# A change to a kernel

A Trainium2 kernel in raw Bass. Each change is traced through the code before it is run; then its result is given, and at the end why.

## The inputs

The reference program's inputs, by name, type and shape:

~~~text
x: float32 [32, 128, 128]
ctx_1024: float32 [32, 77, 128]
L0_xattn_Wq: float32 [128, 128]
L0_xattn_bq: float32 [128]
L0_xattn_Wk: float32 [128, 128]
L0_xattn_bk: float32 [128]
L0_xattn_Wv: float32 [128, 128]
L0_xattn_bv: float32 [128]
L0_xattn_Wo: float32 [128, 128]
L0_xattn_bo: float32 [128]
L0_ffn_Wg: float32 [8, 128]
L0_ffn_W1: float32 [8, 256, 128]
L0_ffn_b1: float32 [8, 256]
L0_ffn_W2: float32 [8, 256, 128]
L0_ffn_b2: float32 [8, 256]
L0_ffn_W3: float32 [8, 128, 256]
L0_ffn_b3: float32 [8, 128]
L1_xattn_Wq: float32 [128, 128]
L1_xattn_bq: float32 [128]
L1_xattn_Wk: float32 [128, 128]
L1_xattn_bk: float32 [128]
L1_xattn_Wv: float32 [128, 128]
L1_xattn_bv: float32 [128]
L1_xattn_Wp: float32 [128, 128]
L1_xattn_bp: float32 [128]
L1_ffn_rW: float32 [128, 8]
L1_ffn_rb: float32 [8]
L1_ffn_W1: float32 [8, 128, 512]
L1_ffn_b1: float32 [8, 512]
L1_ffn_W2: float32 [8, 512, 128]
L1_ffn_b2: float32 [8, 128]
L1_ffn_sW1: float32 [2, 128, 512]
L1_ffn_sb1: float32 [2, 512]
L1_ffn_sW2: float32 [2, 512, 128]
L1_ffn_sb2: float32 [2, 128]
~~~

## The kernel

This version passes the check below. Parts that the changes do not touch are left out, as marked.

~~~python
import numpy as np
import concourse.bass as bass
from concourse import mybir
from contextlib import ExitStack
F32 = mybir.dt.float32
F32R = mybir.dt.float32r
BF16 = mybir.dt.bfloat16
F16 = mybir.dt.float16
I32 = mybir.dt.int32
ALU = mybir.AluOpType
ACT = mybir.ActivationFunctionType
AX = mybir.AxisListType
P = 128
NT = 32
NK = 77
H = 16
DH = P // H
HG = 4
NG = H // HG
E = 8
TOPK = 2
NSH = 2
NPAIR = NT * TOPK
BLK = 256
NB = (NPAIR * P + E * (BLK - 1)) // BLK
F0, F1 = 256, 512
UP = 512
# ... lines 28 to 32 left out
WSC = NSH * B1 + NSH * NC1 + NSH
WMAX = max(W0C, W1C)
NWB = 5
NXR = 8
AHEAD = NXR - 2
NYB = 4
NQ = -(-2 * NB // NYB)
ROW = P + 2
NTOK = NT * P
PITCH = NTOK + BLK
ND = NB - TOPK * NTOK // BLK
NPAD = E + ND
GT = 4
NGRP = NT // GT
CT = GT
NCH = NT // CT
NPS = CT * TOPK
HALF = H // 2
SPAN = HALF * NK
NCK = -(-SPAN // P)
VB = 2 * 6 * 32
V_STAGE = 2 * GT * VB
KVC = P + 2 * H
NC1S = NSH * (F1 // P)
SCALE = float(1.0 / np.sqrt(np.float32(DH)))
EPS = 1e-5
BIG = 3.0e38
K_ID = 0
K_TRI = K_ID + P
K_PAIR = K_TRI + P
K_SAME = K_PAIR + P
K_BD = K_SAME + P
K_H16 = K_BD + P
K_H4 = K_H16 + H
K_REV = K_H4 + HG
K_LT = K_REV + E
K_LE = K_LT + E * E
K_TILE = K_LE + E * E
K_BASE = K_TILE + NB
K_N = K_BASE + E
D_X = GT * 6 * 32
D_N = D_X + GT * P
# ... lines 75 to 92 left out
def chunk_of(b):
    return b % 3 + 2 * (b // 3)
# ... lines 95 to 103 left out
NVP = len(value_pieces())
NVA = 4
NEARLY = 3
U_LAST = NGRP - 1
SETS = ((0, 3), (3, 5), (5, NGRP))
# ... lines 109 to 121 left out
def after(eng, sem, count):
    if isinstance(count, int) and count <= 0:
        return
    eng.wait_ge(sem, count)
def live(n):
    return 0 <= n < NGRP
W_K0 = 4
W_Q0 = W_K0 + P
W_HEAD = W_Q0 + P
# ... lines 131 to 138 left out
W_N = W_R1 + E
def build(nc, a, out):
    ctx = ExitStack()
    with ctx:
        sems = {}
        def S(name):
            if name not in sems:
                sems[name] = ctx.enter_context(nc.semaphore(name))
            return sems[name]
        def sb(name, shape, dt=F32):
            return ctx.enter_context(nc.sbuf_tensor(name, shape, dt))
# ... lines 150 to 155 left out
        sb2 = sb("sb2", [P, 1])
        cst = sb("cst", [P, K_N])
        wa = sb("wa", [P, W_N])
        wq0, wk0, wv0, wo0 = (wa[:, i:i + P] for i in (W_Q0, W_K0, W_V0, W_O0))
# ... lines 160 to 168 left out
        ones_row = sb("ones_row", [1, P])
        ident = cst[:, K_ID:K_TRI]
        kvm_all = sb("kvm_all", [P, NT * KVC])
        wide = [sb(f"wide{g}", [P, 512]) for g in range(NG)]
# ... lines 173 to 244 left out
        pairs = [ctx.enter_context(nc.psum_tensor(f"pair{i}", [P, 1024], F32)) for i in range(4)]
        bank = [p[:, i * 512:(i + 1) * 512] for p in pairs for i in range(2)]
        nums = pairs[1][:].rearrange("p (t c) -> p t c", t=GT)
        xs_dram = [nc.dram_tensor(f"xs_sorted{l}", (E * PITCH + ND * BLK, ROW), F32).ap() for l in range(2)]
        y_dram = [nc.dram_tensor(f"y_tok{l}", (TOPK * NTOK + NPAD * BLK, P), F32).ap() for l in range(2)]
        block = ctx.enter_context(nc.Block())
        def vm(u, t):
            at = (GT * (u % 2) + t) * VB
            return w_all[:, at:at + VB]
        def vm_count(n):
            return 16 * (NVP * n - NVA) if n > 0 else 0
        def value_stage(u):
            at = V_STAGE + u % 2 * GT * P
            return w_all[0:NK, at:at + GT * P]
        def kvm(g):
            return kvm_all[:, g * GT * KVC:(g + 1) * GT * KVC].rearrange("p (t c) -> p t c", t=GT)
        def unit_columns(n):
            return (3, NCK - 3)[n % 2] * P
        def rdx_bank(u):
            return 7 if u == U_LAST else 6
        def proj_bank(u):
            return 5 if u == U_LAST else 6
        def kept_bank(u):
            return 5 if u == U_LAST else 6
        def logit_bank(u):
            return 7 if u == U_LAST else 6
        def rank_bank(l):
            return bank[6 + l]
        def chunk(w, c, n):
            return w[:, c * n:(c + 1) * n]
        @block.sync
        def _(sp):
            def inputs(t0, t1, name):
                sp.dma_start(x_sb[:, t0:t1, :], a["x"][t0:t1].rearrange("b s d -> s b d")).then_inc(S(name), 16)
            def row(i, n, name):
                sp.dma_start(bias[:, i, :], a[n].partition_broadcast(P)).then_inc(S(name), 16)
            def contexts(t0, t1, name):
                sp.dma_start(ctx_all[:, t0 * NK:t1 * NK].rearrange("d (t k) -> d t k", k=NK),
                             a["ctxT"][t0:t1].rearrange("t d k -> d t k")).then_inc(S(name), 16)
# ... lines 284 to 287 left out
            def values(u):
                sp.wait_ge(S("v_kept"), u + 1)
                after(sp, S("pvn_done"), GT * (u - 1))
                at = GT * (u % 2) * VB
                blocks = w_all[:, at:at + GT * VB].rearrange("p (x c) -> p x c", c=VB // 2)
                stage = value_stage(u).rearrange("k (x c) -> k x c", c=P // 2)
                for h, k0, k1, r0, col in value_pieces()[0:NVP if u else NVP - NVA]:
                    sp.dma_start(blocks[r0:r0 + k1 - k0, :, col:col + DH], stage[k0:k1, :, h * DH:(h + 1) * DH])\
                        .then_inc(S("vm_ready"), 16)
# ... lines 297 to 313 left out
                def block_weights(u):
                    after(sp, S("y_sum"), u - NWB + 1)
                    b = u - l * NB
                    e = sp.value_load(e_i[0:1, 0, b:b + 1], min_val=0, max_val=E - 1)
                    sp.dma_start(w_blk[u % NWB][:, 0:wc], wsrc[bass.ds(e, 1)].rearrange("o p c -> p (o c)"))\
                        .then_inc(S(f"w_in{u % NWB}"), 16)
# ... lines 320 to 330 left out
                def tail_rows(k):
                    r = sp.value_load(tail_i[0:1, k:k + 1], min_val=0, max_val=(E - 1) * PITCH + NTOK)
                    sp.dma_start(xs_dram[l][bass.ds(r, BLK), :], a["pads"][k]).then_inc(S("xs_padded"), 16)
# ... lines 334 to 361 left out
            def results(l, c, name, groups):
                for g in groups:
                    r = c * NTOK + g * GT * P
                    sp.dma_start(xa[:, GT * g:GT * (g + 1), c, 0:P],
                                 y_dram[l][r:r + GT * P, :].rearrange("(t p) d -> p t d", p=P))\
                        .then_inc(S(f"{name}{g}"), 16)
# ... lines 368 to 371 left out
        def _(pool):
# ... lines 373 to 384 left out
            def link(ins):
                links[0] += 1
                ins.then_inc(S("pool_link"), 1)
                pool.wait_ge(S("pool_link"), links[0])
# ... lines 389 to 413 left out
            def attention0():
# ... lines 415 to 420 left out
                def keys(u):
                    pool.wait_ge(S("kf_ready"), u + 1)
                    after(pool, S("s_done"), 2 * GT * (u - 1))
                    for t in range(GT):
                        last = g.tensor_tensor(kblk[u % 2][t].rearrange("p (h k) -> p h k", h=HG),
                                               kf4[:, t * NK:(t + 1) * NK].unsqueeze(1).to_broadcast([P, HG, NK]),
                                               cst[:, K_H4:K_REV].unsqueeze(2).to_broadcast([P, HG, NK]), ALU.mult)
                    last.then_inc(S("kblk_ready"), 1)
                for v in range(-1, NGRP):
# ... lines 430 to 441 left out
                    if v == -1:
                        g.tensor_copy(kvm_all[:].rearrange("p (t c) -> p t c", t=NT)[:, :, P + H:KVC],
                                      cst[:, K_H16:K_H4].unsqueeze(1).to_broadcast([P, NT, H])).then_inc(S("kvm_const"), 1)
                    if live(v - 3):
                        scatter(0, v - 3, 4, 6)
# ... lines 447 to 479 left out
            def rows_sorted(l):
                pool.wait_ge(S("xs_padded"), 16 * (l + 1) * E)
                pool.wait_ge(S(f"rows{l}"), TOPK * 16 * NT)
                g.memset(mark[:], 0.0).then_inc(S("sorted"), 1)
# ... lines 484 to 490 left out
        def _(act):
            s_ = nc.scalar
            def first_row(i, n):
                act.dma_start(bias[:, i, :], a[n].partition_broadcast(P)).then_inc(S("bias_in0"), 16)
            act.dma_start(wa[:, 0:W_HEAD], a["wa"][:, 0:W_HEAD]).then_inc(S("head_in"), 16)
            act.dma_start(cst[:], a["cst"]).then_inc(S("cst_in"), 16)
            act.dma_start(wa[:, W_HEAD:W_N], a["wa"][:, W_HEAD:W_N]).then_inc(S("wa_in"), 16)
            first_row(1, "bo0")
# ... lines 499 to 502 left out
            def copy_out(dst, src):
                return s_.activation(dst, src, ACT.Copy)
            def normed(w, t, dst, src):
                return s_.activation(dst, src, ACT.Identity, bias=nmr4[w][:, t:t + 1], scale=rstd4[w][:, t:t + 1])
            def keep_input(l, u):
                act.wait_ge(S("lne_norm"), NGRP * l + u + 1)
                for t in range(GT):
                    last = normed(1, t, xa[:, GT * u + t, :, 0:P],
                                  x_sb[:, GT * u + t, :].unsqueeze(1).to_broadcast([P, TOPK, P]))
                last.then_inc(S(f"xe_ready{l}"), 1)
            def norm_input(l, u, dst):
                act.wait_ge(S("ln_norm"), NGRP * l + u + 1)
                for t in range(GT):
                    last = normed(0, t, dst[:, t * P:(t + 1) * P], x_sb[:, GT * u + t, :])
                last.then_inc(S(f"xn_ready{l}"), 1)
            def tail_rows(l, k):
                act.wait_ge(S("tails"), l + 1)
                r = act.value_load(tail_i[0:1, k:k + 1], min_val=0, max_val=(E - 1) * PITCH + NTOK)
                act.dma_start(xs_dram[l][bass.ds(r, BLK), :], a["pads"][k]).then_inc(S("xs_padded"), 16)
            def context_values(g):
                act.wait_ge(S("cx_vals"), g + 1)
                copy_out(kvm(g)[0:NK, :, 0:P], bank[2 + g % 2][0:NK, :].rearrange("k (t d) -> k t d", t=GT))\
                    .then_inc(S("cx_v"), 1)
            def context_exp(g):
                act.wait_ge(S("cx_sub"), g + 1)
                s_.activation(cxk[g][0:NK, :], cxk[g][0:NK, :], ACT.Exp).then_inc(S("cx_exp"), 1)
            def attention0():
                def exps(T, gs):
                    for gr in gs:
                        G = NG * T + gr
# ... lines 533 to 538 left out
                def kept_turned(u):
                    act.wait_ge(S("xeT_done0"), u + 1)
                    copy_out(xeT0, bank[kept_bank(u)][:]).then_inc(S("xeT_ready0"), 1)
                def input_turned(u):
                    act.wait_ge(S("xnT_done0"), u + 1)
                    copy_out(xnT0, bank[7][:]).then_inc(S("xnT_ready0"), 1)
                def expanded(u):
                    act.wait_ge(S("rdx_done"), u + 1)
                    copy_out(rdx[:], bank[rdx_bank(u)][:]).then_inc(S("rdx_ready"), 1)
                def key_features(u):
                    act.wait_ge(S("k_done"), u + 1)
                    after(act, S("kblk_ready"), u)
                    s_.activation(kf4[:], bank[7][:, 0:GT * NK], ACT.Identity, bias=qk_col[:, 1:2])\
                        .then_inc(S("kf_ready"), 1)
# ... lines 553 to 558 left out
                def queries(u):
                    act.wait_ge(S("q_done0"), u + 1)
                    after(act, S("s_done"), 2 * GT * (u - 1))
                    s_.activation(qT4[u % 2][:], bank[7][:], ACT.Identity, bias=qk_col[:, 0:1])\
                        .then_inc(S("qT_ready"), 1)
# ... lines 564 to 639 left out
                def turned(done, dst, name, u):
                    act.wait_ge(S(done), u + 1)
                    copy_out(dst, bank[0][:]).then_inc(S(name), 1)
# ... lines 643 to 688 left out
        def _(dve):
            v = nc.vector
            links = [0]
            def link(ins):
                links[0] += 1
                ins.then_inc(S("route"), 1)
                dve.wait_ge(S("route"), links[0])
            def choose(l, c, k):
                ts = slice(c * CT, (c + 1) * CT)
                def over_e(ap):
                    return ap.unsqueeze(2).to_broadcast([P, CT, E])
                rev = cst[:, K_REV:K_LT].unsqueeze(1).to_broadcast([P, CT, E])
                if k == 0:
                    after(dve, S("delta"), NCH * l + c)
                    src = lg[:, ts, :]
                else:
                    src = lg2[:]
                    link(v.scalar_tensor_tensor(src, oh[:, ts, 0, :], -BIG, lg[:, ts, :], ALU.mult, ALU.add))
                link(v.reduce_max(top[:, k, :], src, AX.X))
                link(v.tensor_tensor(eqs[:], src, over_e(top[:, k, :]), ALU.is_equal))
                link(v.tensor_tensor(eqs[:], eqs[:], rev, ALU.mult))
                link(v.reduce_max(first[:, k, :], eqs[:], AX.X))
                link(v.tensor_tensor(oh[:, ts, k, :], rev, over_e(first[:, k, :]), ALU.is_equal))
                if k == 1:
                    after(dve, S("gexp"), NCH * l + c - 1)
                    link(v.tensor_tensor(delta[c % 2][:], top[:, 1, :], top[:, 0, :], ALU.subtract))
                    link(v.tensor_tensor(top[:, 0, :], first[:, 0, :], first[:, 1, :], ALU.is_lt))
                    v.tensor_scalar(high_[c % 2][:], top[:, 0, :], float(NTOK), None, ALU.mult).then_inc(S("delta"), 1)
            def sums(l, c):
                n = NPS * E
                dve.wait_ge(S("colsum"), NCH * l + c + 1)
                v.tensor_copy(csum[0:n, c, :], rank_bank(l)[0:n, 0:1].to_broadcast([n, P])).then_inc(S("csum"), 1)
            def slots(l, c):
                ct = CT
                n = NPS
                ts = slice(c * ct, (c + 1) * ct)
                ex = exd[c % 2][:, 0:ct]
                after(dve, S("slots"), NCH * l + c)
                dve.wait_ge(S("gexp"), NCH * l + c + 1)
                link(v.tensor_scalar(wsum[:, 0:ct], ex, 1.0, None, ALU.add))
                link(v.reciprocal(gate[0][:, ts], wsum[:, 0:ct]))
                link(v.tensor_tensor(gate[1][:, ts], ex, gate[0][:, ts], ALU.mult))
                dve.wait_ge(S("ranks"), NCH * l + c + 1)
                for i, (g0, g1) in enumerate(SETS[:-1]):
                    if g1 == c:
                        link(v.tensor_copy(pre[:, i:i + 1], rank_bank(l)[0:1, E - 1:E]))
                link(v.tensor_tensor(posn[:, 0:n, :], rank_bank(l)[:, 0:n * E].rearrange("p (c e) -> p c e", e=E),
                                     cst[:, K_BASE:K_N].unsqueeze(1).to_broadcast([P, n, E]), ALU.add))
                link(v.tensor_tensor(posn[:, 0:n, :], posn[:, 0:n, :], oh[:, ts, :, :].rearrange("p t c e -> p (t c) e"),
                                     ALU.mult))
                link(v.reduce_sum(slot[:, 0:n], posn[:, 0:n, :], AX.X))
                v.tensor_copy(slot_i[:, c * n:(c + 1) * n], slot[:, 0:n]).then_inc(S("slots"), 1)
            def region_tails(l):
                dve.wait_ge(S("counts"), l + 1)
                link(v.tensor_tensor(tail[:], bank[4 - l][0:1, 0:E], cst[0:1, K_BASE:K_N], ALU.add))
                v.tensor_copy(tail_i[:], tail[:]).then_inc(S("tails"), 1)
            def block_list(l):
                link(v.tensor_scalar(cnt[:], bank[4 - l][:, 0:E], float(BLK - 1), None, ALU.add))
                link(v.tensor_copy(cnt_i[:], cnt[:]))
                link(v.tensor_single_scalar(til_i[:], cnt_i[:], 8, ALU.arith_shift_right))
                link(v.tensor_copy(til[:], til_i[:]))
                tb = til[:].unsqueeze(1).to_broadcast([P, E, E])
                link(v.tensor_tensor(tmp64[:, 0], tb, cst[:, K_LE:K_LE + E * E].rearrange("p (a b) -> p a b", a=E),
                                     ALU.mult))
                link(v.reduce_sum(t_end[:], tmp64[:, 0], AX.X))
                link(v.tensor_tensor(tiles[:], cst[0:1, K_TILE:K_TILE + NB], t_end[0:1, E - 1:E].to_broadcast([1, NB]),
                                     ALU.add))
                link(v.tensor_tensor(ecmp[:], t_end[0:1, :].unsqueeze(1).to_broadcast([1, NB, E]),
                                     tiles[:].unsqueeze(2).to_broadcast([1, NB, E]), ALU.is_le))
                link(v.reduce_sum(erow[:, 0, :], ecmp[:], AX.X))
                link(v.tensor_tensor(ecmp[:], ecmp[:], til[0:1, :].unsqueeze(1).to_broadcast([1, NB, E]), ALU.mult))
                link(v.reduce_sum(eblk[:], ecmp[:], AX.X))
                link(v.tensor_tensor(eblk[:], tiles[:], eblk[:], ALU.subtract))
                link(v.tensor_scalar(eblk[:], eblk[:], float(BLK), None, ALU.mult))
                link(v.tensor_scalar(pad_b[:], tiles[:], 0.0, None, ALU.is_lt))
                link(v.tensor_scalar(erow[:, 1, :], erow[:, 0, :], float(PITCH), None, ALU.mult))
                link(v.tensor_tensor(erow[:, 1, :], erow[:, 1, :], eblk[:], ALU.add))
                link(v.scalar_tensor_tensor(erow[:, 1, :], pad_b[:], float(E * PITCH + ND * BLK), erow[:, 1, :],
                                            ALU.mult, ALU.add))
                link(v.tensor_scalar(erow[:, 2, :], pad_b[:], -1.0, float(l + 2), ALU.mult, ALU.add))
                v.tensor_copy(e_i[:], erow[:]).then_inc(S("emap"), 1)
                at = l * NB
                n = len(SETS)
                below = ecmp[:].rearrange("p b e -> p (b e)")[:, 0:n * NYB * NQ].rearrange("p (i u) -> p i u", i=n)
                last = t_end[0:1, E - 2:E - 1]
                link(v.tensor_scalar(pre[:], pre[:], float(BLK - 1), None, ALU.add))
                link(v.tensor_copy(pre_i[:], pre[:]))
                link(v.tensor_single_scalar(pre_i[:], pre_i[:], 8, ALU.arith_shift_right))
                link(v.tensor_copy(until[:, 0:1], last))
                link(v.tensor_copy(until[:, 1:n], pre_i[:]))
                link(v.tensor_tensor(until[:, 1:n], until[:, 1:n], last.to_broadcast([1, n - 1]), ALU.add))
                link(v.memset(below, 0.0))
                if l == 1:
                    link(v.memset(below[:, :, 0:NB], 1.0))
                link(v.tensor_tensor(below[:, :, at:at + NB], tiles[:].unsqueeze(1).to_broadcast([1, n, NB]),
                                     until[:].unsqueeze(2).to_broadcast([1, n, NB]), ALU.is_lt))
                link(v.reduce_sum(low[:].rearrange("p (i k) -> p i k", i=n),
                                  below.rearrange("p i (j k) -> p i k j", k=NYB), AX.X))
                link(v.tensor_scalar(low[:], low[:], float(2 * 16), None, ALU.mult))
                v.tensor_copy(low_i[:], low[:]).then_inc(S("low_set"), 1)
# ... lines 789 to 791 left out
                def copy_x(u):
                    dve.wait_ge(S("xT_done"), u + 1)
                    after(dve, S("up_done"), 2 * (u - 1))
                    v.tensor_copy(xT[u % 2][:], bank[6][:, 0:BLK]).then_inc(S("xT_ready"), 1)
# ... lines 796 to 809 left out
                                    w_blk[u % NWB][:, ycol:ycol + P].unsqueeze(1).to_broadcast([P, 2, P]), ALU.add)\
                        .then_inc(S("y_sum"), 1)
                    dve.wait_ge(S("y_sum"), u + 1)
                    v.tensor_tensor(y[:], y[:], xr[u % NXR][:, :, P + 1:P + 2].to_broadcast([P, 2, P]), ALU.mult)\
                        .then_inc(S("y_ready"), 1)
                u0, u1 = l * NB, (l + 1) * NB
                copy_x(u0)
                for u in range(u0, u1 + 2):
                    if u + 1 < u1:
                        copy_x(u + 1)
                    if u >= u0 + 2:
                        outputs(u - 2)
                    if u < u1 and l == 0:
                        gated(u)
                    if l == 0 and u < 3 * NGRP:
                        context_soft(*divmod(u, 3))
            def shared_add(g):
                dve.wait_ge(S("sT_done"), g + 1)
                xg = x_sb[:, GT * g:GT * (g + 1), :].rearrange("p t d -> p (t d)")
                v.tensor_tensor(xg, xg, bank[7][:], ALU.add).then_inc(S("sx_added"), 1)
            def combine(l, g, c, done):
                dve.wait_ge(S(("low_in", "high_in")[c] + str(g)), 16 * (l + 1))
                xg = x_sb[:, GT * g:GT * (g + 1), :]
                v.tensor_tensor(xg, xg, xa[:, GT * g:GT * (g + 1), c, 0:P], ALU.add).then_inc(S(done), 1)
            def moments(l, w, name, u):
                for t in range(GT):
                    last = v.bn_stats(bns[w][:, t, :], x_sb[:, GT * u + t, :])
                link(last)
                if name == "ln" and l == 0:
                    after(dve, S("ln_norm"), u)
                for t in range(GT):
                    last = v.bn_aggr(mv4[w][:, t, :], bns[w][:, t, :])
                last.then_inc(S(f"{name}_var"), 1)
            def heads(ap):
                return ap.rearrange("p (h d) -> p h d", d=DH)
            def context_shift(g):
                k = heads(bank[g % 2][0:NK, :])
                dve.wait_ge(S("cx_keys"), g + 1)
                after(dve, S("cx_sub"), g)
                link(v.reduce_max(cxm[0:NK, 0, :], k, AX.X))
                v.tensor_tensor(heads(cxk[g][0:NK, :]), k, cxm[0:NK, 0, :].unsqueeze(2).to_broadcast([NK, GT * H, DH]),
                                ALU.subtract).then_inc(S("cx_sub"), 1)
            def context_soft(g, step):
                cx = heads(cxk[g][0:NK, :])
                if step == 0:
                    dve.wait_ge(S("cx_exp"), g + 1)
                    after(dve, S("cx_soft"), g)
                    link(v.reduce_sum(cxm[0:NK, 1, :], cx, AX.X))
                if step == 1:
                    link(v.reciprocal(cxm[0:NK, 2, :], cxm[0:NK, 1, :]))
                if step == 2:
                    v.tensor_tensor(cx, cx, cxm[0:NK, 2, :].unsqueeze(2).to_broadcast([NK, GT * H, DH]), ALU.mult)\
                        .then_inc(S("cx_soft"), 1)
            def context_kept(g):
                got = pairs[2 + g % 2][:].rearrange("p (b c) -> p b c", b=2)[:, :, 0:2 * (P + 1)]\
                    .rearrange("p b (t c) -> p b t c", t=2)
                kv = kvm(g).rearrange("p (b t) c -> p b t c", b=2)
                dve.wait_ge(S("kvp_done"), g + 1)
                v.tensor_tensor(kv[:, :, :, 0:P], got[:, :, :, 0:P],
                                cst[:, K_BD:K_H16].unsqueeze(1).unsqueeze(1).to_broadcast([P, 2, 2, P]), ALU.mult)
                v.tensor_tensor(kv[:, :, :, P:P + H],
                                cst[:, K_H16:K_H4].unsqueeze(1).unsqueeze(1).to_broadcast([P, 2, 2, H]),
                                got[:, :, :, P:P + 1].to_broadcast([P, 2, 2, H]), ALU.mult).then_inc(S("kvm_ready"), 1)
            def attention0():
                def score(ab):
                    return pairs[0][:].rearrange("q (b c) -> q b c", b=2)[:, :, 0:HG * NK]\
                        .rearrange("q b (h k) -> q b h k", h=HG)
                def score_max(T, ab):
                    dve.wait_ge(S("s_done"), 2 * T + ab + 1)
                    link(v.reduce_max(smax[ab][:].rearrange("q (b h) -> q b h", b=2), score(ab), AX.X))
                def score_sub(T, ab):
                    after(dve, S("t_done"), NG * (T - 1) + 2 * ab + 2)
                    v.tensor_tensor(sm[ab][:, 0:SPAN].rearrange("q (b h k) -> q b h k", b=2, k=NK), score(ab),
                                    smax[ab][:].rearrange("q (b h) -> q b h", b=2).unsqueeze(3)
                                    .to_broadcast([P, 2, HG, NK]), ALU.subtract).then_inc(S("s_sub"), 1)
                def tiles(u):
                    return x_sb[:, GT * u:GT * (u + 1), :]
                def inverse_sums(u):
                    dve.wait_ge(S("pvd_done"), GT * (u + 1))
                    v.reciprocal(rden[:], bank[5][:, 0:P]).then_inc(S("rden"), 1)
                def logits(u):
                    dve.wait_ge(S("logit_done0"), u + 1)
                    v.tensor_copy(lg[:, GT * u:GT * (u + 1), :], bank[logit_bank(u)][:, 0:GT * E].rearrange("p (t e) -> p t e", e=E))\
                        .then_inc(S("lg_ready0"), 1)
                    dve.wait_ge(S("lg_ready0"), u + 1)
                def output(u):
                    dve.wait_ge(S("rdx_ready"), u + 1)
                    dve.wait_ge(S("pvn_done"), GT * (u + 1))
                    v.tensor_tensor(oT0, bank[4][:], rdx[:], ALU.mult).then_inc(S("o_ready0"), 1)
                def residual(u):
                    dve.wait_ge(S("proj_done0"), u + 1)
                    dve.wait_ge(S("x_bias0"), u + 1)
                    v.tensor_tensor(tiles(u), tiles(u), bank[proj_bank(u)][:].rearrange("p (t d) -> p t d", t=GT), ALU.add)\
                        .then_inc(S("x_added0"), 1)
                    dve.wait_ge(S("x_added0"), u + 1)
                def first_window(v_, s):
                    if s == 0 and live(v_ - 3):
                        slots(0, v_ - 3)
                    if s == 1 and live(v_ - 2):
                        logits(v_ - 2)
                    if s == 2 and live(v_ - 2):
                        choose(0, v_ - 2, 0)
                    if s == 3 and live(v_ - 1):
                        residual(v_ - 1)
                def second_window(v_, s):
                    if s == 0 and live(v_ - 1):
                        inverse_sums(v_ - 1)
                    if s == 1 and live(v_ - 1):
                        output(v_ - 1)
                    if s == 2 and live(v_ - 2):
                        choose(0, v_ - 2, 1)
                    if s == 3 and live(v_ - 2):
                        sums(0, v_ - 2)
                    if s == 3 and live(v_ - 1):
                        moments(0, 1, "lne", v_ - 1)
                    if s == (3 if v_ < 0 else 1) and live(v_ + 2):
                        dve.wait_ge(S(f"x_in{min(v_ + 2, NEARLY)}"), 16)
                        moments(0, 0, "ln", v_ + 2)
                dve.wait_ge(S("x_in0"), 16)
                moments(0, 0, "ln", 0)
                dve.wait_ge(S("cst_in"), 16)
                v.memset(ones_b[:], 1.0).then_inc(S("dve_const"), 1)
                v.tensor_copy(tri[:], cst[:, K_TRI:K_PAIR]).then_inc(S("dve_const"), 1)
                v.tensor_copy(pairm[:], cst[:, K_PAIR:K_SAME]).then_inc(S("dve_const"), 1)
                v.tensor_copy(same[:], cst[:, K_SAME:K_BD]).then_inc(S("dve_const"), 1)
                dve.wait_ge(S("head_in"), 16)
                v.tensor_copy(rden[:], qk_col[:, 2:3].to_broadcast([P, P])).then_inc(S("bv_wide"), 1)
                dve.wait_ge(S("kvm_const"), 1)
                for T in range(-GT, NT):
                    v_, s = divmod(T, GT)
                    if live(v_):
                        score_max(T, 0)
                        score_sub(T, 0)
                    first_window(v_, s)
                    if live(v_):
                        score_max(T, 1)
                        score_sub(T, 1)
                    second_window(v_, s)
                    if T == -2:
                        dve.wait_ge(S("bv_done"), 1)
                        dve.wait_ge(S("bias_in0"), 32)
                        v.tensor_tensor(bias[:, 0, :], bank[6][:, 0:P], bias[:, 1, :], ALU.add)\
                            .then_inc(S("bias0_ready"), 1)
                inverse_sums(U_LAST)
                slots(0, U_LAST - 2)
                output(U_LAST)
                v.tensor_copy(rden[:], qk_col[:, 3:4].to_broadcast([P, P])).then_inc(S("bv_wide"), 1)
                residual(U_LAST)
                moments(0, 1, "lne", U_LAST)
                logits(U_LAST - 1)
                choose(0, U_LAST - 1, 0)
                choose(0, U_LAST - 1, 1)
                sums(0, U_LAST - 1)
                context_shift(0)
                slots(0, U_LAST - 1)
                context_shift(1)
                logits(U_LAST)
                choose(0, U_LAST, 0)
                choose(0, U_LAST, 1)
                sums(0, U_LAST)
                region_tails(0)
                block_list(0)
                slots(0, U_LAST)
                for g in range(2, NGRP):
                    context_shift(g)
                dve.wait_ge(S("bv_done"), 2)
                dve.wait_ge(S("bias_in1"), 16 * 3)
                v.tensor_tensor(bias[:, 5, :], bank[5][:, 0:P], bias[:, 5, :], ALU.add).then_inc(S("bias1_ready"), 1)
            attention0()
            routed(0)
            def shared_bias():
                dve.wait_ge(S("ws_in"), 16)
                sbc = NSH * (B1 + NC1)
                link(v.tensor_tensor(sb2[:], w_sh[:, sbc:sbc + 1], w_sh[:, sbc + 1:sbc + 2], ALU.add))
                v.tensor_scalar(sb2[:], sb2[:], 1.0 / NSH, None, ALU.mult).then_inc(S("sb2_ready"), 1)
            def attention1():
                def over_d(ap):
                    return ap.unsqueeze(2).to_broadcast([P, GT * H, DH])
                def tiles(u):
                    return x_sb[:, GT * u:GT * (u + 1), :]
                def add_results(u):
                    combine(0, u, 0, "comb0")
                    dve.wait_ge(S("comb0"), u + 1)
                    combine(0, u, 1, "combined0")
                def with_bias(u):
                    dve.wait_ge(S("xn_ready1"), u + 1)
                    v.tensor_tensor(tiles(u), tiles(u), bias[:, 5, :].unsqueeze(1).to_broadcast([P, GT, P]), ALU.add)\
                        .then_inc(S("x_bias1"), 1)
                def query(u):
                    dve.wait_ge(S("q1_done"), u + 1)
                    link(v.tensor_tensor(qb4.rearrange("p (t d) -> p t d", t=GT),
                                         bank[1][:].rearrange("p (t d) -> p t d", t=GT),
                                         bias[:, 2, :].unsqueeze(1).to_broadcast([P, GT, P]), ALU.add))
                    link(v.reduce_max(fmax4[:], heads(qb4), AX.X))
                    v.tensor_tensor(heads(qb4), heads(qb4), over_d(fmax4[:]), ALU.subtract).then_inc(S("f_sub"), 1)
                def logits(u):
                    dve.wait_ge(S("logit_done1"), u + 1)
                    link(v.tensor_tensor(lg[:, GT * u:GT * (u + 1), :],
                                         bank[1][:, 0:GT * E].rearrange("p (t e) -> p t e", e=E),
                                         rb[:].unsqueeze(1).to_broadcast([P, GT, E]), ALU.add))
                def output(u):
                    def by_tile(ap):
                        return ap.rearrange("p (t h d) -> p t h d", t=GT, d=DH)
                    def over(a, b):
                        return frec4[:, :, a:b].unsqueeze(3).to_broadcast([P, GT, H, DH])
                    dve.wait_ge(S("num_done1"), u + 1)
                    link(v.reciprocal(frec4[:], nums[:, :, P:KVC]))
                    v.tensor_tensor(by_tile(o4), nums[:, :, 0:P].rearrange("p t (h d) -> p t h d", d=DH), over(0, H),
                                    ALU.mult)
                    link(v.tensor_tensor(by_tile(e4), by_tile(e4), over(H, 2 * H), ALU.mult))
                    v.tensor_tensor(o4, o4, e4, ALU.add).then_inc(S("o_ready1"), 1)
                def residual(u):
                    dve.wait_ge(S("proj_done1"), u + 1)
                    dve.wait_ge(S("x_bias1"), u + 1)
                    v.tensor_tensor(tiles(u), tiles(u), bank[1][:].rearrange("p (t d) -> p t d", t=GT), ALU.add)\
                        .then_inc(S("x_added1"), 1)
                    dve.wait_ge(S("x_added1"), u + 1)
                for u in range(-2, NGRP + 2):
                    if live(u):
                        with_bias(u)
                    if live(u + 1):
                        dve.wait_ge(S("combined0"), u + 2)
                        moments(1, 0, "ln", u + 1)
                    if u == -1:
                        for g in range(3, NGRP):
                            context_kept(g)
                        shared_bias()
                    if live(u):
                        query(u)
                    if live(u + 2):
                        add_results(u + 2)
                    if live(u - 3):
                        shared_add(u - 3)
                    if live(u - 1):
                        logits(u - 1)
                        choose(1, u - 1, 0)
                        choose(1, u - 1, 1)
                    if live(u):
                        output(u)
                    if live(u - 1):
                        sums(1, u - 1)
                        if u == NGRP:
                            region_tails(1)
                        slots(1, u - 1)
                    if live(u):
                        residual(u)
                        moments(1, 1, "lne", u)
                    if u == NGRP:
                        block_list(1)
                shared_add(NGRP - 1)
            for g in range(3):
                context_kept(g)
            attention1()
            routed(1)
            for g0, g1 in SETS:
                for g in range(g0, g1):
                    dve.wait_ge(S("sx_added"), g + 1)
                    combine(1, g, 0, "comb1")
                for g in range(g0, g1):
                    dve.wait_ge(S("comb1"), g + 1)
                    combine(1, g, 1, "x_final")
        @block.tensor
        def _(pe):
            mm = nc.tensor.matmul
            def one(out_, l_, r_):
                return mm(out_, l_, r_, start=True, stop=True)
            def turn(out_, in_):
                return nc.tensor.transpose(out_, in_, ident)
            oh2 = oh[:].rearrange("p t c e -> p (t c e)")
            def column_sums(l, c):
                n = NPS * E
                pe.wait_ge(S("delta"), NCH * l + c + 1)
                after(pe, S("csum"), NCH * l + c - 1)
                one(rank_bank(l)[0:n, 0:1], oh2[:, c * n:(c + 1) * n], ones_b[:]).then_inc(S("colsum"), 1)
            def ranks(l, c):
                n = NPS * E
                pe.wait_ge(S("csum"), NCH * l + c + 1)
                after(pe, S("slots"), NCH * l + c - 1)
                o_ = rank_bank(l)[:, 0:n]
                mm(o_, tri[:], oh2[:, c * n:(c + 1) * n], start=True, stop=False)
                for k in range(c):
                    mm(o_, csum[0:n, k, :], same[0:n, 0:n], start=False, stop=False)
                mm(o_, csum[0:n, c, :], pairm[0:n, 0:n], start=False, stop=True).then_inc(S("ranks"), 1)
                if c == NCH - 1:
                    for k in range(NCH):
                        last = mm(bank[4 - l][:, 0:E], csum[0:n, k, :], same[0:n, 0:E], start=(k == 0),
                                  stop=(k == NCH - 1))
                    last.then_inc(S("counts"), 1)
            def context_values(g):
                after(pe, S("cx_v"), g - 1)
                for t in range(GT):
                    at = (GT * g + t) * NK
                    last = one(bank[2 + g % 2][0:NK, t * P:(t + 1) * P], ctx_all[:, at:at + NK], wv1)
                last.then_inc(S("cx_vals"), 1)
            def context_keys(g):
                after(pe, S("cx_sub"), g - 1)
                mm(bank[g % 2][0:NK, :], ones_row[:, 0:NK], bias[0:1, 3, :].unsqueeze(1).to_broadcast([1, GT, P]),
                   start=True, stop=False)
                for t in range(GT):
                    at = (GT * g + t) * NK
                    last = mm(bank[g % 2][0:NK, t * P:(t + 1) * P], ctx_all[:, at:at + NK], wk1,
                              start=False, stop=(t == GT - 1))
                last.then_inc(S("cx_keys"), 1)
            def context_product(g):
                pe.wait_ge(S("cx_soft"), g + 1)
                after(pe, S("kvm_ready"), g - 1)
                for t in range(GT):
                    at = t // 2 * 512 + t % 2 * (P + 1)
                    last = one(pairs[2 + g % 2][:, at:at + P + 1], cxk[g][0:NK, t * P:(t + 1) * P],
                               kvm(g)[0:NK, t, 0:P + 1])
                last.then_inc(S("kvp_done"), 1)
            def attention0():
                def tile(ap, t):
                    return ap[:, t * P:(t + 1) * P]
                def turns4(b, src, name):
                    for t in range(GT):
                        last = turn(tile(bank[b], t), tile(src, t))
                    last.then_inc(S(name), 1)
                def score(T, ab):
                    u, t = divmod(T, GT)
                    if t == 0 and ab == 0:
                        pe.wait_ge(S("qT_ready"), u + 1)
                        pe.wait_ge(S("kblk_ready"), u + 1)
                    after(pe, S("s_sub"), 2 * T + ab)
                    for i in range(2):
                        r = slice(32 * (2 * ab + i), 32 * (2 * ab + i) + 32)
                        last = one(bank[i][:, 0:HG * NK], tile(qT4[u % 2], t)[r, :], kblk[u % 2][t][r, :])
                    last.then_inc(S("s_done"), 1)
                def turns(T, gs):
                    for gr in gs:
                        G = NG * T + gr
# ... lines 1141 to 1145 left out
                def weights_of(T, gr, i):
                    c = chunk_of(3 * (gr % 2) + i)
                    return tile(pT[T % 2][gr // 2 * 2 + c // 3], c % 3)
# ... lines 1149 to 1177 left out
                def logits(u):
                    pe.wait_ge(S("xeT_ready0"), u + 1)
                    for t in range(GT):
                        last = one(bank[logit_bank(u)][:, t * E:(t + 1) * E], tile(xeT0, t), wr[0])
                    last.then_inc(S("logit_done0"), 1)
                def expand(u):
# ... lines 1184 to 1186 left out
                    for t in range(GT):
                        last = one(tile(bank[rdx_bank(u)], t), dcst[:, D_X + t * P:D_X + (t + 1) * P], rden[:])
                    last.then_inc(S("rdx_done"), 1)
                def kept_turned(u):
# ... lines 1191 to 1196 left out
                def keys(u):
# ... lines 1198 to 1200 left out
                    pe.wait_ge(S(f"ctx_in{min(u, NEARLY)}"), 16)
                    one(bank[7][:, 0:GT * NK], wk0, ctx_all[:, u * GT * NK:(u + 1) * GT * NK])\
                        .then_inc(S("k_done"), 1)
                def values(u):
                    pe.wait_ge(S("kf_ready"), u + 1)
                    if u == 0:
                        pe.wait_ge(S("wa_in"), 16)
                    for t in range(GT):
                        at = (GT * u + t) * NK
                        last = one(tile(bank[7 if u else 5], t)[0:NK, :], ctx_all[:, at:at + NK], wv0)
                    last.then_inc(S("v_done"), 1)
                def input_turned(u):
# ... lines 1213 to 1218 left out
                def query(u):
                    pe.wait_ge(S("xnT_ready0"), u + 1)
                    one(bank[7][:], wq0, xnT0).then_inc(S("q_done0"), 1)
                def project(u):
                    pe.wait_ge(S("o_ready0"), u + 1)
                    for t in range(GT):
                        last = one(tile(bank[proj_bank(u)], t), tile(oT0, t), wo0)
                    last.then_inc(S("proj_done0"), 1)
                for T in range(-GT, NT):
# ... lines 1228 to 1257 left out
                    if s == 1 and live(v + 1):
                        values(v + 1)
                    if s == 2 and live(v - 1):
                        project(v - 1)
                    if s == 2 and live(v + 1):
                        query(v + 1)
                    if s == 3 and live(v - 2):
                        ranks(0, v - 2)
                    if T == -3:
                        pe.wait_ge(S("bv_wide"), 1)
                        one(bank[6][:, 0:P], rden[:], wo0).then_inc(S("bv_done"), 1)
                        pe.wait_ge(S("dve_const"), 4)
                summed(NT - 1)
                weighted(NT - 1)
                expand(U_LAST)
                pe.wait_ge(S("s_sub"), 2 * NT)
                pe.wait_ge(S("bias_in0"), 32)
                context_keys(0)
                kept_turned(U_LAST - 1)
                project(U_LAST)
                logits(U_LAST - 1)
                context_keys(1)
                context_values(0)
                context_values(1)
                column_sums(0, U_LAST - 1)
                ranks(0, U_LAST - 1)
                kept_turned(U_LAST)
                context_values(2)
                logits(U_LAST)
                context_keys(2)
                context_values(3)
                pe.wait_ge(S("slots"), U_LAST)
                column_sums(0, U_LAST)
                ranks(0, U_LAST)
                pe.wait_ge(S("bv_wide"), 2)
                one(bank[5][:, 0:P], rden[:], wp1).then_inc(S("bv_done"), 1)
                for g in range(3, NGRP):
                    context_keys(g)
                    if live(g + 1):
                        context_values(g + 1)
            def routed(l):
                nc_ = (NC0, NC1)[l]
                nu = UP // P
                u0, u1 = l * NB, (l + 1) * NB
                def h_count(u):
                    return NC0 * NB * l + nc_ * (u - u0)
                def turn_x(u):
                    pe.wait_ge(S(f"xr_in{u % NXR}"), 16 * (u // NXR + 1))
                    after(pe, S("xT_ready"), u)
                    for t in range(2):
                        last = turn(bank[6][:, t * P:(t + 1) * P], xr[u % NXR][:, t, 0:P])
                    last.then_inc(S("xT_done"), 1)
                def up(u):
                    k, w = u % 2, w_blk[u % NWB]
                    pe.wait_ge(S("xT_ready"), u + 1)
                    pe.wait_ge(S(f"w_in{u % NWB}"), 16 * (u // NWB + 1))
                    after(pe, S("h_ready"), h_count(max(u - 1, u0)))
                    for c in range(nu):
                        last = one(chunk(bank[2 * k + c // 2], c % 2, BLK), chunk(w, c, P), xT[k][:])
                        if c % 2 == 1:
                            last.then_inc(S("up_done"), 1)
                def down(u):
                    k, w = u % 2, w_blk[u % NWB]
                    after(pe, S("y_sum"), u - 1)
                    pe.wait_ge(S("h_ready"), h_count(u + 1))
                    for t in range(2):
                        for c in range(nc_):
                            last = mm(bank[4 + k][:, t * P:(t + 1) * P], hT[k][:, c, t * P:(t + 1) * P],
                                      chunk(w, nu + c, P), start=(c == 0), stop=(c == nc_ - 1))
                    last.then_inc(S("down_done"), 1)
                turn_x(u0)
                for u in range(u0, u1 + 1):
                    if u + 1 < u1:
                        turn_x(u + 1)
                    if u < u1:
                        up(u)
                    if u > u0:
                        down(u - 1)
            attention0()
            pe.wait_ge(S("emap"), 1)
            pe.wait_ge(S("bias1_ready"), 1)
            pe.wait_ge(S("cx_v"), NGRP)
            routed(0)
            pe.wait_ge(S("y_sum"), NB)
            for g in range(NGRP - 2):
                context_product(g)
            pe.wait_ge(S("ws_in"), 16)
            def attention1():
                def tile(ap, t):
                    return ap[:, t * P:(t + 1) * P]
                def half(u, k):
                    i, down = divmod(16 * (u - 1) - 8 + k, 2)
                    if not down and 0 <= i < NC1S * NGRP:
                        shared_up(i)
                    if down and 1 <= i <= NC1S * NGRP:
                        shared_down(i - 1)
                def shared_up(i):
                    g, c = divmod(i, NC1S)
                    s, c = divmod(c, NC1)
                    pe.wait_ge(S("xeT_ready1"), g + 1)
                    after(pe, S("sh_ready"), i - 1)
                    one(bank[4 + i % 2][:], w_sh[:, s * B1 + c * P:s * B1 + (c + 1) * P],
                        xeT_all[:, g * GT * P:(g + 1) * GT * P]).then_inc(S("sup_done"), 1)
                def shared_down(i):
                    g, c = divmod(i, NC1S)
                    s, k = divmod(c, NC1)
                    pe.wait_ge(S("sh_ready"), i + 1)
                    if c == 0:
                        after(pe, S("sy_ready"), g)
                    wd = s * B1 + UP + k * P
                    mm(bank[6][:], w_sh[:, wd:wd + P], hS[i % 4][:], start=(c == 0), stop=(c == NC1S - 1))\
                        .then_inc(S("sdown_step"), 1)
                def shared_turn(u):
                    pe.wait_ge(S("sy_ready"), u + 1)
                    pe.wait_ge(S("slots"), NCH + min(u + 2, NGRP))
                    after(pe, S("sx_added"), u)
                    for t in range(GT):
                        last = turn(tile(bank[7], t), tile(yS[u % 2], t))
                    last.then_inc(S("sT_done"), 1)
                def turns(src, name):
                    for t in range(GT):
                        last = turn(tile(bank[0], t), src(t))
                    last.then_inc(S(name), 1)
                def input_turned(u):
                    pe.wait_ge(S("xn_ready1"), u + 1)
                    after(pe, S("oT_ready1"), u)
                    turns(lambda t: tile(xn4, t), "xnT_done1")
                def query(u):
                    pe.wait_ge(S("xnT_ready1"), u + 1)
                    after(pe, S("x_added1"), u)
                    for t in range(GT):
                        last = one(tile(bank[1], t), tile(xnT4, t), wq1)
                    last.then_inc(S("q1_done"), 1)
                def expert_turned(u):
                    pe.wait_ge(S("xe_ready1"), u + 1)
                    turns(lambda t: xa[:, GT * u + t, 0, 0:P], "xeT_done1")
                def exps_turned(u):
                    pe.wait_ge(S("f_exp"), u + 1)
                    after(pe, S("xeT_ready1"), u)
                    turns(lambda t: tile(e4, t), "eT_done1")
                def logits(u):
                    pe.wait_ge(S("xeT_ready1"), u + 1)
                    for t in range(GT):
                        last = one(bank[1][:, t * E:(t + 1) * E], tile(xeT_all, GT * u + t), wr[1])
                    last.then_inc(S("logit_done1"), 1)
                def values(u):
                    pe.wait_ge(S("eT_ready1"), u + 1)
                    if u == 0:
                        pe.wait_ge(S("kvm_ready"), NGRP)
                    for t in range(GT):
                        last = one(nums[:, t, 0:KVC], tile(eT4, t), kvm_all[:, (GT * u + t) * KVC:(GT * u + t + 1) * KVC])
                    last.then_inc(S("num_done1"), 1)
                def out_turned(u):
                    pe.wait_ge(S("o_ready1"), u + 1)
                    turns(lambda t: tile(o4, t), "oT_done1")
                def project(u):
                    pe.wait_ge(S("oT_ready1"), u + 1)
                    for t in range(GT):
                        last = one(tile(bank[1], t), tile(oT4, t), wp1)
                    last.then_inc(S("proj_done1"), 1)
                for u in range(NGRP + 2):
                    def fill(*ks):
                        for k in ks:
                            half(u, k)
                    if live(u):
                        input_turned(u)
                    if u == 0:
                        for g in range(NGRP - 2, NGRP):
                            context_product(g)
                    fill(0, 1)
                    if live(u):
                        query(u)
                    fill(2, 3)
                    if live(u - 1):
                        expert_turned(u - 1)
                    fill(4, 5)
                    if live(u):
                        exps_turned(u)
                    if live(u - 1):
                        logits(u - 1)
                    fill(6, 7)
                    if live(u):
                        values(u)
                    fill(8, 9)
                    if live(u - 1):
                        after(pe, S("sx_added"), u - 2)
                        column_sums(1, u - 1)
                    fill(10)
                    if live(u):
                        out_turned(u)
                    fill(11)
                    if live(u - 1):
                        ranks(1, u - 1)
                    fill(12)
                    if live(u):
                        project(u)
                    if live(u - 2):
                        shared_turn(u - 2)
                    fill(13, 14, 15)
            attention1()
            pe.wait_ge(S("emap"), 2)
            routed(1)
def kernel(**inputs):
    import concourse.bacc as _bacc
    from concourse.bass_utils import run_bass_kernel_spmd as _run
    i = {k: np.asarray(v) for k, v in inputs.items()}
    A0, A1, M0, M1 = "L0_xattn_", "L1_xattn_", "L0_ffn_", "L1_ffn_"
    def cols(v):
        return v.reshape(v.shape[0], -1, P).transpose(0, 2, 1)
    def rows(v):
        return np.broadcast_to(v[:, None, :], (E, P, P))
    def halves(w):
        e, f, d = w.shape
        return w.reshape(e, f // P, P, d).transpose(0, 2, 1, 3).reshape(e, P, f // P * d)
    w0 = np.concatenate([i[M0 + "W1"].transpose(0, 2, 1), i[M0 + "W2"].transpose(0, 2, 1),
                         halves(i[M0 + "W3"].transpose(0, 2, 1)),
                         cols(i[M0 + "b1"]), cols(i[M0 + "b2"]), rows(i[M0 + "b3"])], axis=2)
    w1 = np.concatenate([i[M1 + "W1"], halves(i[M1 + "W2"]), cols(i[M1 + "b1"]), rows(i[M1 + "b2"])], axis=2)
    ws = np.concatenate([np.concatenate([i[M1 + "sW1"][s], halves(i[M1 + "sW2"])[s]], axis=1) for s in range(NSH)]
                        + [cols(i[M1 + "sb1"])[s] for s in range(NSH)]
                        + [cols(i[M1 + "sb2"])[s] for s in range(NSH)], axis=1)
    wa = np.concatenate([i[n][:, None] for n in (A0 + "bq", A0 + "bk", A0 + "bv", A1 + "bv")]
                        + [i[A0 + "Wk"].T, i[A0 + "Wq"].T, i[A0 + "Wv"].T, i[A0 + "Wo"].T, i[M0 + "Wg"].T]
                        + [i[A1 + "Wq"].T, i[A1 + "Wk"].T, i[A1 + "Wv"].T, i[A1 + "Wp"].T, i[M1 + "rW"]], axis=1)
    pp, tt, cc = np.ogrid[:P, :NT, :TOPK]
    ids = (cc * NTOK + tt * P + pp).reshape(P, -1).astype(np.int32)
    pads = np.zeros((NPAD, BLK, ROW), np.float32)
    pads[:, :, P] = (TOPK * NTOK + np.arange(NPAD * BLK, dtype=np.int32).reshape(NPAD, BLK)).view(np.float32)
    arrays = {
        "x": i["x"], "ids": ids, "pads": pads, "ctxT": i["ctx_1024"].transpose(0, 2, 1), "cst": constants(), "dcst": spread_constants(), "w0": w0, "w1": w1,
        "ws": ws,
        "wa": wa, "rb": i[M1 + "rb"], "bo0": i[A0 + "bo"], "bq1": i[A1 + "bq"], "bk1": i[A1 + "bk"], "bp1": i[A1 + "bp"],
    }
    arrays = {"in_" + k: np.ascontiguousarray(v) for k, v in arrays.items()}
    nc = _bacc.Bacc("TRN2", target_bir_lowering=False, num_devices=1)
    aps = {k[3:]: nc.dram_tensor(k, v.shape, mybir.dt.from_np(v.dtype), kind="ExternalInput").ap()
           for k, v in arrays.items()}
    out = nc.dram_tensor("out", (NT, P, P), F32, kind="ExternalOutput").ap()
    build(nc, aps, out)
    r = _run(nc, [arrays], core_ids=[0])
    return r.results[0]["out"]
~~~

## The check

Each version is built for the chip and then run in the instruction-level simulator with its race detector on. The run must end, and the outputs must be finite and agree with the reference within bounds. A version can fail by a data race, a semaphore race, a deadlock, NaN or inf, wrong values, a read of memory that it has not written, or a refusal by the build. The simulator fills memory that was never written with NaN and refuses most reads of bytes that still belong to an earlier tile.

## Change 1, to the kernel above

~~~diff
--- before.py
+++ after.py
@@ -967,10 +967,12 @@
                 choose(0, U_LAST, 0)
                 choose(0, U_LAST, 1)
                 sums(0, U_LAST)
+                context_shift(2)
                 region_tails(0)
                 block_list(0)
+                context_shift(3)
                 slots(0, U_LAST)
-                for g in range(2, NGRP):
+                for g in range(4, NGRP):
                     context_shift(g)
                 dve.wait_ge(S("bv_done"), 2)
                 dve.wait_ge(S("bias_in1"), 16 * 3)
@@ -1415,6 +1417,10 @@
                     for t in range(GT):
                         last = one(tile(bank[1], t), tile(oT4, t), wp1)
                     last.then_inc(S("proj_done1"), 1)
+                def keep_clock(n):
+                    for _ in range(n):
+                        one(bank[5][:], ident, cst[:, 0:512])
+                keep_clock(6)
                 for u in range(NGRP + 2):
                     def fill(*ks):
                         for k in ks:
@@ -1427,6 +1433,8 @@
                     fill(0, 1)
                     if live(u):
                         query(u)
+                    if u < 2:
+                        keep_clock(2)
                     fill(2, 3)
                     if live(u - 1):
                         expert_turned(u - 1)
@@ -1438,6 +1446,8 @@
                     fill(6, 7)
                     if live(u):
                         values(u)
+                    if u == 0:
+                        keep_clock(3)
                     fill(8, 9)
                     if live(u - 1):
                         after(pe, S("sx_added"), u - 2)
~~~

### Trace

1. The diff, hunk by hunk.
 - DVE, attention0 tail: `context_shift(2)` moves to directly after `sums(0, U_LAST)`, `context_shift(3)` to between `block_list(0)` and `slots(0, U_LAST)`, and the loop now starts at 4. It touches banks 0 and 1, `cxm`, `cxk[2]`, `cxk[3]`, `cx_keys` and `cx_sub`.
 - PE, attention1: a new `keep_clock(n)` issues n matmuls into all of `bank[5]` from `ident` and `cst[:, 0:512]`, with no wait and no increment. Six run before the u loop.
 - Two more run after `query(u)` for u = 0 and 1.
 - Three more run after `values(0)`.

2. Can `context_shift(2)` deadlock? It waits for `cx_keys` >= 3. PE runs `context_keys(2)` before `column_sums(0, U_LAST)`, with `after(pe, S("cx_sub"), 1)`. DVE has already executed `context_shift(0)` and `(1)`, so `cx_sub` reaches 2. `sums(0, 7)` itself waits for `colsum` 8, which PE issues after `context_keys(2)`. The wait is therefore met without any later DVE work.

3. Can `context_shift(3)` deadlock? It needs `cx_keys` >= 4. PE must first pass `ranks(0, 7)`, which waits for `csum` 8 and `slots` 6, then `bv_wide` 2, then `cx_sub` >= 2. All come from DVE instructions ahead of this point. `context_keys(3)` precedes `context_values(4)`, so it needs no `cx_v` beyond the 2 that `context_values(3)` already asked for. PE does not ask for `slots` 8 before it. No cycle appears in the printed lines.

4. Is the scratch safe? `cxm` row 0 is reused only after `after(dve, S("cx_sub"), g)`, so the previous subtraction has completed. Order 0, 1, 2, 3, 4..7 is kept, so the counts of `cx_sub` still mean the same groups. The allocation of `cxk` is in left-out lines; nothing printed shows an alias, and that is left there.

5. Is the new matmul legal? `K_BD` = 4 * 128 = 512, so `cst[:, 0:512]` is the four initialised 128-column constants. Both operands are fp32 in SBUF with 128 partitions. The output is 512 fp32 columns, exactly one bank, which the Trainium skill's PSUM page gives as the limit. `one` sets start and stop, so no accumulation depends on old bits.

6. Who holds `bank[5]` when the first `keep_clock(6)` runs? `bank[5]` is the second half of `pairs[2]`. `context_product(g)` writes `pairs[2 + g % 2]`, at `t // 2 * 512 + t % 2 * (P + 1)`; for even g, t = 2 and 3 land in bank 5, columns 0 to 257. Before attention1 PE runs g = 0..5 (`range(NGRP - 2)`, NGRP = 8).
 - g = 4 waits for `kvm_ready` >= 3 and fills banks 4 and 5.
 - g = 5 waits for `kvm_ready` >= 4 and fills banks 6 and 7.
 - Then `pe.wait_ge(S("ws_in"), 16)`, a weight load, and `keep_clock(6)` follows.

7. Has DVE read group 4 by then? `context_kept(4)` waits for `kvp_done` 5, reads `got` from both banks of `pairs[2]`, and its second instruction raises `kvm_ready` to 5. DVE runs g = 0, 1, 2 before attention1 and g = 3..7 at u = -1. The strongest count PE has seen is 4, which comes from `context_kept(3)`. Could `ws_in` order it? That semaphore speaks for a DMA of `w_sh`, and DVE's own wait on it is in `shared_bias()`, after all the `context_kept` calls. Nothing makes PE wait for count 5: the old code's next use of pair 2 is `context_product(6)`, whose `after(pe, S("kvm_ready"), 5)` supplied that wait, and `keep_clock(6)` stands ahead of it. So the six writes to bank 5 and the DVE reads of bank 5 are unordered. The write covers columns 0:512, so it overlaps the read bytes as well as the bank. The skill's PSUM page says TensorE writing while VectorE reads the same bank and quadrant is a collision.

8. The u = 0 placement has the same shape. After `context_product(6)` fills banks 4 and 5, `context_product(7)` waits for `kvm_ready` only up to 6, and `query(0)` waits for `xnT_ready1` 1. `keep_clock(2)` can overwrite group 6 before `context_kept(6)` gives 7.

9. The other calls: after `values(0)` PE has waited for `kvm_ready` 8, so `keep_clock(3)` finds bank 5 free. At u = 1, `half(1, k)` starts i = 0 at k = 8 and writes bank 5 first at k = 10, later in PE order than `keep_clock(2)`. Both close.

10. Weighing: the DVE moves close on the printed counts. The missing `kvm_ready` >= 5 ahead of `keep_clock(6)` is a structural lack of order, present on every schedule. Overwritten products could also make `kvm` wrong, but only through that same race, which the detector should meet first. The forecast is a data race on PSUM bank 5 between the PE filler matmuls and `context_kept(4)`.

Verdict before the run: it fails with a data race (chance of passing: 4 in 100).

### Result

The version failed with a data race.

~~~text
PsumBankConflict: PSUM bank conflict (core 0): PE WRITE(pair2) and the earlier DVE READ(pair2) both use PSUM bank 5, partitions 0-31, and nothing orders them: the earlier instruction is DVE instruction #761 and engine PE is only synchronized with DVE instructions through #759.
Prior Instruction I-8193 : DVE TensorTensor out=[dt.float32@kvm_all_set+2688:[[5120, 128], [160, 4], [1, 16]]] in=[dt.float32@cst_set+640:[[843, 128], [0, 2], [0, 2], [1, 16]], dt.float32@pair2_set+128:[[1024, 128], [512, 2], [129, 2], [0, 16]]] op=AluOpType.mult  update:S[kvm_ready]++1
Current Instruction I-12203 :  PE Matmult wait:S[ws_in]>=16 out=[dt.float32@pair2_set+512:[[1024, 128], [1, 512]]] in=[dt.float32@cst_set:[[843, 128], [1, 512]], dt.float32@cst_set:[[843, 128], [1, 128]]] start_tensor_calc=True stop_tensor_calc=True tile_size=(128, 128) tile_position=(0, 0) 
~~~

## Trying a fix

Step 7 found it: offset 2688 makes DVE #761 the `kvm_ready` instruction of `context_kept(4)`, while PE, which also waits `ws_in`, is synchronized through #759, group 3. `keep_clock(6)` set it off; it needs count 5. Step 8's `keep_clock(2)` needs 7, mended likewise.

~~~diff
--- before.py
+++ after.py
@@ -1421,4 +1421,5 @@
                     for _ in range(n):
                         one(bank[5][:], ident, cst[:, 0:512])
+                pe.wait_ge(S("kvm_ready"), NGRP - 3)
                 keep_clock(6)
                 for u in range(NGRP + 2):
@@ -1435,4 +1436,5 @@
                         query(u)
                     if u < 2:
+                        pe.wait_ge(S("kvm_ready"), NGRP - 1)
                         keep_clock(2)
                     fill(2, 3)
~~~

Counts 5 and 7 follow the last reads of bank 5 by groups 4 and 6. The new risk is deadlock, but `context_kept(4)` needs only `kvp_done` 5, already issued, and results that `input_turned(0)` needs anyway; `context_kept(6)` needs `context_product(6)`, issued before the second wait. At u = 1 count 8 has been awaited, and `shared_up(1)` comes later. A hidden conflict in left-out lines remains possible, though unlikely. Chance of passing: 92 in 100.

The patched version passed the check.

The run confirms that counts 5 and 7 suffice in the simulator and that the added waits do not deadlock; the patched version was not run on a chip. Both waits cure the fault by supplying missing order, though neither was tested alone. At u = 1 the second is redundant, after `values(0)` has waited for 8. Given up is overlap: the first six filler matmuls can no longer run before DVE finishes `context_kept(4)`, nor the two at u = 0 before it finishes `context_kept(6)`.

## Why change 1 failed

The deciding rule is order per PSUM bank and quadrant: a TensorE write must be ordered after an earlier VectorE read there, and the wait on `ws_in` did not supply that order. Before the change, `after(pe, S("kvm_ready"), g - 1)` in `context_product` protected the reads of group 4, and the wait for 8 in `values(0)` protected those of group 6. A chip is exposed too: the Trainium skill's PSUM page calls such an overlap in one bank and quadrant a `PSUM_COLLISION`, and the write could replace unread products (not run).

The trace in hindsight. Step 7 decided it, and the message bears it out. Step 3 leaves out the explicit `pe.wait_ge(S("slots"), U_LAST)`, a wait for 7, but `slots(0, U_LAST - 1)` stands earlier on DVE, so its conclusion holds. Step 4 rested on left-out allocations. The second fault, step 8's `keep_clock(2)` at u = 0, is not in the message; the patched version waits for 7 there, so no run shows that fault by itself. The patched version keeps the moved `context_shift` calls, so its pass settles steps 2 and 3 for this check.

To carry over. When filler matmuls without waits are put ahead of existing PE work, find the last access by another engine to the chosen PSUM bank and the count PE has already waited for. The wait that protected the bank may belong to a later instruction that the filler now precedes.
